# A change to a kernel

A Trainium2 kernel in raw Bass. Each change is traced through the code before it is run; then its result is given, and at the end why.

## The inputs

From the reference program:

~~~python
kernel_name = 'mk_xattn_ffn_d2_seqx_r8_77def8'
~~~

The reference program's inputs, by name, type and shape:

~~~text
x: float32 [4, 512, 128]
ctx_1024: float32 [4, 32, 128]
mask_BxS2_bk0: bool [4, 32]
L0_xattn_qkv_w: float32 [384, 128]
L0_xattn_qkv_b: float32 [384]
L0_xattn_sa_out_w: float32 [128, 128]
L0_xattn_sa_out_b: float32 [128]
L0_xattn_in_proj_w: float32 [384, 128]
L0_xattn_in_proj_b: float32 [384]
L0_xattn_mha_out_w: float32 [128, 128]
L0_xattn_mha_out_b: float32 [128]
L0_xattn_lin1_w: float32 [512, 128]
L0_xattn_lin1_b: float32 [512]
L0_xattn_lin2_w: float32 [128, 512]
L0_xattn_lin2_b: float32 [128]
L0_xattn_ln1_g: float32 [128]
L0_xattn_ln1_b: float32 [128]
L0_xattn_ln2_g: float32 [128]
L0_xattn_ln2_b: float32 [128]
L0_xattn_ln3_g: float32 [128]
L0_xattn_ln3_b: float32 [128]
L0_ffn_gate_w: float32 [128, 8]
L0_ffn_gate_b: float32 [8]
L0_ffn_w1: float32 [8, 128, 128]
L0_ffn_b1: float32 [8, 128]
L0_ffn_w2: float32 [8, 128, 128]
L0_ffn_b2: float32 [8, 128]
L1_xattn_ln_x_w: float32 [128]
L1_xattn_ln_x_b: float32 [128]
L1_xattn_ln_l_w: float32 [128]
L1_xattn_ln_l_b: float32 [128]
L1_xattn_Wq: float32 [128, 512]
L1_xattn_Wkv: float32 [128, 1024]
L1_xattn_q_scale: float32 [64]
L1_xattn_k_scale: float32 [64]
L1_xattn_Wo: float32 [512, 128]
L1_xattn_ln_o_w: float32 [128]
L1_xattn_ln_o_b: float32 [128]
L1_ffn_gate_weight: float32 [32, 128]
L1_ffn_e_score_correction_bias: float32 [32]
L1_ffn_experts_gate_up: float32 [32, 128, 128]
L1_ffn_experts_down: float32 [32, 128, 64]
L1_ffn_shared_gate_w: float32 [128, 128]
L1_ffn_shared_up_w: float32 [128, 128]
L1_ffn_shared_down_w: float32 [128, 128]
~~~

## The kernel

This version passes the check below. Parts that the changes do not touch are left out, as marked.

~~~python
from contextlib import ExitStack
import concourse.bass as bass
from concourse import mybir
F32, F16, BF16, U8 = mybir.dt.float32, mybir.dt.float16, mybir.dt.bfloat16, mybir.dt.uint8
ALU = mybir.AluOpType
ACT = mybir.ActivationFunctionType
AX = mybir.AxisListType
P = 128
B, S, M = 4, 512, 32
NT = S // P
H0, D0 = 8, 16
FF = 512
FC = FF // P
E0, K0 = 8, 2
H1, D1 = 8, 64
INNER = H1 * D1
PAIRS = H1 // 2
HG = P // M
E1, I1 = 32, 64
EP = E1 // 2
PLANES = EP + 1
NG, TG, K1 = 8, 4, 6
GS = E1 // NG
ROUTE_SCALE = 2.5
SIM_SCALE = 8.0
EPS = 1e-5
L2_EPS = 1e-12
SENT = -3.0e38
PICK = 3.0e38
MASKED = 1.0e30
EXP_ROOM = 80.0
WS = 2.0 ** 10
AS = 2.0 ** 6
DS = 1.0 / (WS * AS)
QS = 2.0 ** 8
LNS = (6, 2)
PARTS = 3
SLAB_A = [("ident", P), ("head_of_row", H0),
# ... lines 39 to 42 left out
SLAB_B = [("lin2T", FC * P), ("gate_w", E0), ("w2", E0 * P), ("Wo", PAIRS * P),
          ("route_wT", E1), ("downT", EP * P), ("sh_downT", P)]
SLAB_S = [("lin1T", FF), ("w1", E0 * P), ("Wk", INNER), ("Wv", INNER), ("Wq", INNER)]
SLAB_G = [("gateT", EP * P), ("upT", EP * P)]
SLAB_H = [("sh_gateT", P), ("sh_upT", P)]
ROWS = [("ln3_g", P), ("ln3_b", P), ("lno_w", P), ("lno_b", P), ("gate_b", E0), ("route_b", E1),
        ("qs_row", D1), ("ks_row", D1)]
LAYER0 = (["x_stats", "x_norm", "x_turn", "fold", "fold_back", "n1_norm", "n1_turn", "q0", "scores", "exp0",
           "probs", "probs_turn", "ca", "ca_back", "n2_norm", "n2_turn"] + [("lin1", k) for k in range(FC)] +
          ["lin2", "lin2_back", "n3_norm", "y_stats", "y_norm", "y_turn", "gate0", "comb0_turn"] +
          [("expert", e) for e in range(E0)] + ["moe_out", "moe_back", "lat_norm", "lat_turn"])
ATTN = []
for _g in range(H1 // HG):
    ATTN.append(("ctx", _g, 0))
    ATTN += [("own", _h, _kt) for _h in range(_g * HG, (_g + 1) * HG) for _kt in range(NT)]
NS = len(ATTN)
LAG = 2
TILES = [[("qk_rows", 0)], [], [("v_rows", 0), ("l2norm", 0)]]
for _k in range(1, NT):
    TILES += [[("halves", _k - 1), ("qk_rows", _k)], [("turn_A", _k - 1)],
              [("turn_B", _k - 1), ("v_rows", _k), ("l2norm", _k)]]
TILES += [[("halves", NT - 1)], [("turn_A", NT - 1)], [("turn_B", NT - 1)]]
PAIR_AT = [14, 23, 32, NS + LAG - 1]
LAYER1 = ([("attn", n) for n in range(NS + LAG + 2)] +
          ["wo", "wo_back", "no_norm", "z_stats", "z_norm", "z_turn", "route", "route_pick", "comb1_turn"] +
          [("ffn", p) for p in range(PLANES)] + ["ffn_out", "ffn_back"])
EARLY = [0, 0, 3, 4, 5, 5, 8, 9, 10, 11, 12, 15, 16, 18, 18, 21, 22, 23, 24, 25, 26, 27, 27, 28, 29, 32, 33, 36]
LATE = [("attn", NS + LAG), ("attn", NS + LAG + 1), "wo", "wo_back", "no_norm", "z_stats", "z_turn", "route",
        "route_pick", "route_pick", ("ffn", 0), ("ffn", 2)]
PROLOGUE = [("set_up", 0)]
for _step in LAYER0:
    PROLOGUE.append(_step)
    if _step in ("fold", "q0", "ca_back", "lin2"):
        PROLOGUE.append(("set_up", 1 + ("fold", "q0", "ca_back", "lin2").index(_step)))
def merged():
    at = {}
    def put(after, stream, steps):
        at.setdefault(after, []).extend((stream, s) for s in steps)
    experts = LAYER0.index(("expert", 0))
    for at_attn, step in zip(EARLY, LAYER0[:experts], strict=True):
        put(("attn", at_attn), 0, [step])
    for after, step in zip(LATE, LAYER0[experts:], strict=True):
        put(after, 0, [step])
    for p, steps in zip(range(3, PLANES), TILES[:-1], strict=True):
        put(("ffn", p), 2, steps)
    put("ffn_back", 2, TILES[-1])
    return [s for x in LAYER1 for s in [(1, x)] + at.get(x, [])]
BODY = merged()
def width(cols):
    return sum(n for _, n in cols)
def offsets(cols):
    at, out = 0, {}
    for name, n in cols:
        out[name] = (at, n)
        at += n
    return out
def two_layer_kernel(nc, x, ctx_in, mask, slab_a, slab_b, slab_s, slab_g, slab_h, rows, b2_in, sel0_in, sel1_in,
                     out):
    with ExitStack() as stack:
        def sb(name, shape, dt=F32):
            return stack.enter_context(nc.sbuf_tensor("s_" + name, shape, dt))
        def sem(name):
            return stack.enter_context(nc.semaphore(name))
        def sem2(name):
            return [sem(f"{name}_layer{hf}") for hf in range(2)]
        X0 = sb("X0", [P, NT * P])
        X = sb("X", [P, 2, NT * P])
        Y = sb("Y", [P, NT * P])
# ... lines 111 to 153 left out
        WA, WB = sb("WA", [P, width(SLAB_A)]), sb("WB", [P, width(SLAB_B)])
        RW = sb("RW", [P, width(ROWS)])
        WH = sb("WH", [P, width(SLAB_H)])
        halves = sb("halves", [P, 2, width(SLAB_S) + width(SLAB_G) + width(SLAB_H)], F16)
        WSP = vt[:, :, :, :].rearrange("p t a d -> p (t a d)")[:, 0:width(SLAB_S)]
        WG = big[:, :, :, :].rearrange("p k h s -> p (k h s)").bitcast(F32)[:, 0:width(SLAB_G)]
# ... lines 160 to 164 left out
        def W(name, k=None, n=P):
            return where[name] if k is None else where[name][:, k * n:(k + 1) * n]
        def W16(name, part, k=0, n=P):
            at = split_at[name][0] + k * n
            return halves[:, part, at:at + n]
        PIECES = [("lin1T", 0, FF), ("w1", 0, E0 * P), ("Wk", 0, INNER), ("Wv", 0, INNER), ("Wq", 0, INNER)]
# ... lines 171 to 176 left out
        b2 = sb("b2", [PARTS * E0, P])
        b2r = sb("b2r", [PARTS * E0, P])
        b2p = sb("b2p", [PARTS * E0, PARTS, P], BF16)
# ... lines 180 to 200 left out
        sqc, vctx, kcn = fr[:, 0, :], fr[:, 1, :], fr[:, 2, :]
        PS = stack.enter_context(nc.psum_tensor("PS", [P, 8, 512], F32))
        TR, MM, SA, SB_ = 0, 1, 2, 3
        def bank(hf, which):
            return PS[:, 4 * hf + which, :]
        ctx_loaded, wa_in, ws_in, wb_in, wg_in, small_in = (sem(n) for n in (
            "ctx_loaded", "wa_in", "ws_in", "wb_in", "wg_in", "small_in"))
        x_loaded, x0_free, y_ready, stored = (sem(n) for n in ("x_loaded", "x0_free", "y_ready", "stored"))
        su_pe, su_act, su_dve, su_pool = (sem(n) for n in ("su_pe", "su_act", "su_dve", "su_pool"))
        high_done, low_done = sem("high_done"), sem("low_done")
        dve_step, pool_step = sem("dve_step"), sem("pool_step")
        staged0, staged1 = sem("staged0"), sem("staged1")
        stats_ready, rstd_ready, nrm_ready, nrmT_psum, feat_ready, split_ready = (sem2(n) for n in (
            "stats_ready", "rstd_ready", "nrm_ready", "nrmT_psum", "feat_ready", "split_ready"))
        prod_psum, res_ready, resT_psum = (sem2(n) for n in ("prod_psum", "res_ready", "resT_psum"))
        q0_psum, q0_ready, score_psum, centred, exped, rec_ready, probs_ready, probT_psum, pT0_ready, pT1_ready = (
            sem(n) for n in ("q0_psum", "q0_ready", "score_psum", "centred", "exped", "rec_ready", "probs_ready",
                             "probT_psum", "pT0_ready", "pT1_ready"))
        lin1_psum, hid_ready = sem("lin1_psum"), sem("hid_ready")
        gate_psum, comb_ready, combT_psum, combT_ready = (sem2(n) for n in (
            "gate_psum", "comb_ready", "combT_psum", "combT_ready"))
        h_psum, w0_psum, relu_ready, gated, down_done, moe_ready = (sem(n) for n in (
            "h_psum", "w0_psum", "relu_ready", "gated", "down_done", "moe_ready"))
        x_moved = sem("x_moved")
        qk_psum, v_psum, sq_ready, ssq_ready, rn_ready, qk_used, low_ready = (sem(n) for n in (
            "qk_psum", "v_psum", "sq_ready", "ssq_ready", "rn_ready", "qk_used", "low_ready"))
        high_qk = sem("high_qk")
        v_ready, qT_psum, kA_psum, kB_psum, qT_ready, kA_ready, kB_ready = (sem(n) for n in (
            "v_ready", "qT_psum", "kA_psum", "kB_psum", "qT_ready", "kA_ready", "kB_ready"))
        sim_psum, exp_done, pv_done, head_psum, head_out, pair_ready = (sem(n) for n in (
            "sim_psum", "exp_done", "pv_done", "head_psum", "head_out", "pair_ready"))
        wo_ready, sig_ready = sem("wo_ready"), sem("sig_ready")
        g_psum, u_psum, w1_psum, silu_ready, u_gated, act_ready, ffn_down, ffn_ready = (sem(n) for n in (
            "g_psum", "u_psum", "w1_psum", "silu_ready", "u_gated", "act_ready", "ffn_down", "ffn_ready"))
        block = stack.enter_context(nc.Block())
        @block.sync
        def _(sp):
            def batch(dram, b):
                return dram[bass.ds(b, 1)].rearrange("o (p t) f -> p (o t f)", p=P)
# ... lines 240 to 242 left out
            sp.dma_start(WSP, slab_s).then_inc(ws_in, 16)
            sp.dma_start(RW[:, :], rows[0, :].partition_broadcast(P)).then_inc(small_in, 16)
            sp.dma_start(maskb[:, :], mask).then_inc(small_in, 16)
            sp.dma_start(b2[:, :], b2_in).then_inc(small_in, 16)
            sp.dma_start(sel0[:, :], sel0_in).then_inc(small_in, 16)
            sp.dma_start(sel1[:, :], sel1_in).then_inc(small_in, 16)
            sp.dma_start(WB[:, :], slab_b).then_inc(wb_in, 16)
            sp.dma_start(WG, slab_g).then_inc(wg_in, 16)
# ... lines 251 to 264 left out
        def _(pe):
            mm = nc.tensor.matmul
            def turn(dst, src):
                for t in range(NT):
                    last = nc.tensor.transpose(dst[:, t * P:(t + 1) * P], src[:, t * P:(t + 1) * P], ident)
                return last
            def mm3(dst, stat_parts, mov_parts, start=True, stop=True):
                mm(dst, stat_parts[0], mov_parts[0], start=start, stop=False)
                mm(dst, stat_parts[0], mov_parts[1], start=False, stop=False)
                return mm(dst, stat_parts[1], mov_parts[0], start=False, stop=stop)
            def set_up(part):
                if part == 0:
                    pe.wait_ge(ctx_loaded, 16)
                    pe.wait_ge(wa_in, 16)
                    nc.tensor.transpose(PS[:, 4, 0:P], ctx_tok, ident).then_inc(su_pe, 1)
                    mm(PS[:, 5, 0:P], W("sa_wv"), W("sa_oT"), start=True, stop=True).then_inc(su_pe, 1)
                    mm(PS[:, 6, 0:1], W("sa_oT"), W("sa_bv"), start=True, stop=True).then_inc(su_pe, 1)
                    pe.wait_ge(su_act, 1)
                    mm(PS[:, 7, 0:P], W("wkT"), memT, start=True, stop=True)
                    mm(PS[:, 7, P:2 * P], W("wvT"), memT, start=True, stop=True).then_inc(su_pe, 1)
                    pe.wait_ge(su_dve, 2)
                    nc.tensor.transpose(PS[:, 4, 0:P], ctx_nrm, ident).then_inc(su_pe, 1)
                elif part == 2:
                    pe.wait_ge(su_dve, 3)
                    pe.wait_ge(su_act, 2)
                    for k in range(2 * B):
                        last = mm(PS[:, 5 + k // 4, k % 4 * P:(k % 4 + 1) * P], Vb_all[:, k * P:(k + 1) * P],
                                  W("mha_oT"), start=True, stop=True)
                    last.then_inc(su_pe, 1)
                elif part == 3:
                    pe.wait_ge(ws_in, 16)
                    pe.wait_ge(su_act, 3)
                    mm(PS[:, 7, :], ctx_nT, W("Wk"), start=True, stop=True).then_inc(su_pe, 1)
                    mm(PS[:, 4, :], ctx_nT, W("Wv"), start=True, stop=True).then_inc(su_pe, 1)
                elif part == 4:
                    pe.wait_ge(small_in, 80)
                    pe.wait_ge(su_dve, 5)
                    pe.wait_ge(su_act, 4)
                    for s in range(2):
                        dst = PS[:, 5 + s, :].bitcast(F16).rearrange("p (h k) -> p h k", k=P)
                        for h in range(H1):
                            last = nc.tensor.transpose(dst[:, h, :], k16[:, h, s * D1:s * D1 + P], id16[:, :])
                    last.then_inc(su_pe, 1)
            def layer0(step, b):
                name, k = step if isinstance(step, tuple) else (step, 0)
                def tokens_to_features(n, turned, dst):
                    pe.wait_ge(nrm_ready[0], b * LNS[0] + n)
                    turn(bank(0, dst), nrm[:, 0, :]).then_inc(nrmT_psum[0], 1)
                def features_to_tokens(n):
                    pe.wait_ge(res_ready[0], b * 3 + n)
                    turn(bank(0, TR), res[:, 0, :]).then_inc(resT_psum[0], 1)
                if name == "x_turn":
                    tokens_to_features(1, 1, MM)
                elif name == "fold":
                    pe.wait_ge(feat_ready[0], b * 5 + 1)
                    pe.wait_ge(su_act, 2)
                    mm(bank(0, SA), foldT[:, :], feat[:, 0, :], start=True, stop=True).then_inc(prod_psum[0], 1)
                elif name == "fold_back":
                    features_to_tokens(1)
                elif name == "n1_turn":
                    tokens_to_features(2, 2, MM)
                elif name == "q0":
# ... lines 327 to 374 left out
                elif name == "comb0_turn":
                    pe.wait_ge(comb_ready[0], b + 1)
                    dst = bank(0, SB_).bitcast(BF16)
                    for t in range(NT):
                        last = nc.tensor.transpose(dst[0:PARTS * E0, t * P:(t + 1) * P],
                                                   part0[:, t, :, :].rearrange("p k e -> p (k e)"), idb[:, :])
                    last.then_inc(combT_psum[0], 1)
                elif name in ("expert", "moe_out"):
                    e = k if name == "expert" else E0
                    if e < E0:
                        if e == 0:
                            pe.wait_ge(split_ready[0], b * 3 + 2)
                            pe.wait_ge(low_done, 2)
                        if e >= 2:
                            pe.wait_ge(relu_ready, b * E0 + e - 1)
                        mm3(bank(0, (TR, MM)[e % 2]), [W16("w1", s, e) for s in range(2)],
                            [xh[:, :], xl[:, :]]).then_inc(h_psum, 1)
                    if e == 0:
                        pe.wait_ge(combT_ready[0], b + 1)
                        pe.wait_ge(su_dve, 7)
                        for s in range(PARTS):
                            mm(bank(0, SB_), b2p[:, s, :], comb0T[:, :], start=(s == 0), stop=False)
                    else:
                        pe.wait_ge(gated, b * E0 + e)
                        mm(bank(0, SB_), W("w2", e - 1), er[:, 2 + (e - 1) % 2, :], start=False, stop=(e == E0))\
                            .then_inc(down_done, 1)
                    if e < E0:
                        mm(bank(0, SA), sel0[:, e * P:(e + 1) * P], comb0T[:, :], start=True, stop=True)\
                            .then_inc(w0_psum, 1)
# ... lines 404 to 408 left out
            def tiles(step, b):
                name, k = step
                n = b * NT + k + 1
                lat = [z[:, k * P:(k + 1) * P] for z in (lath, latl)]
                def turn16(which, src, at):
                    dst = bank(0, which).bitcast(F16).rearrange("p (h k) -> p h k", k=P)
                    for h in range(H1):
                        last = nc.tensor.transpose(dst[:, h, :], src[:, h, at:at + P], id16[:, :])
                    return last
                if name == "qk_rows":
                    if k == 0:
                        pe.wait_ge(split_ready[0], b * 3 + 3)
                        pe.wait_ge(low_done, len(PIECES))
                    else:
                        pe.wait_ge(qk_used, n - 1)
                    mm3(bank(0, MM), lat, [W16("Wq", s, 0, INNER) for s in range(2)])
                    mm3(bank(0, SA), lat, [W16("Wk", s, 0, INNER) for s in range(2)]).then_inc(qk_psum, 1)
                elif name == "v_rows":
                    if k > 0:
                        pe.wait_ge(kA_ready, n - 1)
                    mm3(bank(0, SB_), lat, [W16("Wv", s, 0, INNER) for s in range(2)]).then_inc(v_psum, 1)
                elif name == "turn_A":
                    pe.wait_ge(low_ready, n)
                    if k > 0:
                        pe.wait_ge(kB_ready, n - 1)
                    turn16(TR, q16, 0).then_inc(qT_psum, 1)
                    pe.wait_ge(v_ready, n)
                    turn16(SB_, k16, 0).then_inc(kA_psum, 1)
                elif name == "turn_B":
                    pe.wait_ge(qT_ready, n)
                    turn16(TR, k16, D1).then_inc(kB_psum, 1)
            def layer1(step, b):
                name, k = step if isinstance(step, tuple) else (step, 0)
                def values(n):
                    kind, h, kt = ATTN[n]
                    pe.wait_ge(exp_done, b * NS + n + 1)
                    if kind == "ctx":
                        return
                    if kt == 0 and h >= 2:
                        pe.wait_ge(head_out, b * H1 + h - 1)
                    mm(bank(1, SA + h % 2), vt[:, kt, h // 2, D1 * (h % 2):D1 * (h % 2) + P], pr[:, kt, :],
                       start=(kt == 0), stop=False).then_inc(pv_done, 1)
                    if kt == NT - 1:
                        mm(bank(1, SA + h % 2), vc[:, h, :], pc[:, h // HG, :], start=False, stop=True)\
                            .then_inc(head_psum, 1)
# ... lines 454 to 515 left out
                        mm(bank(1, SB_), W("downT", p - 1) if p <= EP else W("sh_downT"),
                           fr[:, 2 + (p - 1) % 2, :], start=(p == 1), stop=(p == PLANES)).then_inc(ffn_down, 1)
                    if p < EP:
                        mm(bank(1, SA), sel1[:, p * P:(p + 1) * P], comb1T[:, :], start=True, stop=True)\
                            .then_inc(w1_psum, 1)
                elif name == "ffn_back":
                    pe.wait_ge(ffn_ready, b + 1)
                    turn(bank(1, TR), res[:, 1, :]).then_inc(resT_psum[1], 1)
            for step in PROLOGUE:
                set_up(step[1]) if step[0] == "set_up" else layer0(step, 0)
            for step in sum(TILES, []):
                tiles(step, 0)
            with pe.Fori(0, B - 1) as i:
                for stream, step in BODY:
                    (layer0, layer1, tiles)[stream](step, i if stream == 1 else i + 1)
            for step in LAYER1:
                layer1(step, B - 1)
        @block.scalar
        def _(act):
            def copy(dst, src, scale=1.0):
                return nc.scalar.activation(dst, src, ACT.Copy, scale=scale)
            def affine(dst, src, scale, bias):
                return nc.scalar.activation(dst, src, ACT.Identity, bias=bias, scale=scale)
            def set_up(part):
                if part == 0:
                    act.wait_ge(su_pe, 1)
                    copy(memT, PS[:, 4, 0:P]).then_inc(su_act, 1)
                    act.wait_ge(su_pe, 2)
                    copy(foldT[:, :], PS[:, 5, 0:P]).then_inc(su_act, 1)
                    act.wait_ge(su_pe, 5)
                    affine(ctx_nT, PS[:, 4, 0:P], W("lnx_w"), W("lnx_b")).then_inc(su_act, 1)
                elif part == 2:
                    act.wait_ge(su_pe, 6)
                    copy(Vp_all[:, :, :, :].rearrange("p b h c -> p (b h) c"),
                         PS[:, 5:7, :].rearrange("p a (h c) -> p (a h) c", c=P)).then_inc(su_act, 1)
                elif part == 3:
                    act.wait_ge(su_pe, 7)
                    nc.scalar.activation(sqc, PS[:, 7, :], ACT.Square).then_inc(su_act, 1)
                    act.wait_ge(su_pe, 8)
                    copy(vctx, PS[:, 4, :]).then_inc(su_act, 1)
            def split_high(n):
                nm, c0, cols = PIECES[n]
                if nm in dict(SLAB_G) or nm in dict(SLAB_H):
                    act.wait_ge(wg_in, 32)
                else:
                    act.wait_ge(ws_in, 16)
                at = split_at[nm][0] + c0
                copy(halves[:, 0, at:at + cols], W(nm)[:, c0:c0 + cols], WS).then_inc(high_done, 1)
            def layer0(step, b):
                name, k = step if isinstance(step, tuple) else (step, 0)
                def features_out(n, scale=None, bias=None, scaled_at=None, high=None):
                    act.wait_ge(nrmT_psum[0], b * 5 + n)
                    src, dst = bank(0, MM), feat[:, 0, :]
                    last = copy(dst, src) if scale is None else affine(dst, src, scale, bias)
                    if high is not None:
                        last = copy(high, src, AS) if scale is None else \
                            affine(high, src, scaled[:, scaled_at:scaled_at + 1],
                                   scaled[:, scaled_at + 1:scaled_at + 2])
                    last.then_inc(feat_ready[0], 1)
                if name == "x_turn":
                    features_out(1)
                elif name == "n1_turn":
                    features_out(2, W("ln1_g"), W("ln1_b"))
                elif name == "q0":
                    act.wait_ge(q0_psum, b + 1)
                    affine(q0T[:, :], bank(0, SA), 1.0, W("bq")).then_inc(q0_ready, 1)
                elif name == "exp0":
                    act.wait_ge(centred, b + 1)
                    nc.scalar.activation(sc, sc, ACT.Exp, scale=float(D0) ** -0.5).then_inc(exped, 1)
                elif name == "probs_turn":
                    act.wait_ge(probT_psum, b + 1)
                    copy(pT[:, 0, :], bank(0, SA)).then_inc(pT0_ready, 1)
                elif name == "n2_turn":
                    features_out(3, W("ln2_g"), W("ln2_b"), 0, xh[:, :])
                elif name == "lin1":
                    act.wait_ge(lin1_psum, b * FC + k + 1)
                    nc.scalar.activation(hT[:, k, :], bank(0, (SA, SB_, TR, MM)[k]), ACT.Relu,
                                         bias=W("lin1_b")[:, k:k + 1], scale=DS).then_inc(hid_ready, 1)
                elif name == "y_turn":
                    features_out(4, high=xh[:, :])
                elif name == "comb0_turn":
                    act.wait_ge(combT_psum[0], b + 1)
                    copy(comb0T[:, :], bank(0, SB_).bitcast(BF16)[0:PARTS * E0, 0:S]).then_inc(combT_ready[0], 1)
                elif name == "expert":
                    act.wait_ge(h_psum, b * E0 + k + 1)
                    if k >= 2:
                        act.wait_ge(gated, b * E0 + k - 1)
                    nc.scalar.activation(er[:, k % 2, :], bank(0, (TR, MM)[k % 2]), ACT.Relu,
                                         bias=W("b1")[:, k:k + 1], scale=DS).then_inc(relu_ready, 1)
                elif name == "moe_out":
                    act.wait_ge(down_done, b * E0 + E0)
                    copy(res[:, 0, :], bank(0, SB_)).then_inc(moe_ready, 1)
                elif name == "lat_turn":
                    features_out(5, W("lnl_w"), W("lnl_b"), 2, lath[:, :])
            def tiles(step, b):
                name, k = step
                n = b * NT + k + 1
                at = slice(k * P, (k + 1) * P)
                if name == "qk_rows":
                    act.wait_ge(qk_psum, n)
                    if k > 0:
                        act.wait_ge(ssq_ready, n - 1)
                    nc.scalar.activation(sq, PS[:, MM:SB_, :], ACT.Square).then_inc(sq_ready, 1)
                elif name == "v_rows":
                    act.wait_ge(v_psum, n)
                    v4 = bank(0, SB_).rearrange("p (a h d) -> p a h d", h=2, d=D1)
                    for hh in range(2):
                        last = copy(vt[:, k, :, 2 * hh * D1:(2 * hh + 1) * D1], v4[:, :, hh, :], DS)
                    last.then_inc(v_ready, 1)
                elif name == "turn_A":
                    act.wait_ge(qT_psum, n)
                    copy(qT[:, :, at], bank(0, TR).bitcast(F16).rearrange("p (h k) -> p h k", k=P))\
                        .then_inc(qT_ready, 1)
                    act.wait_ge(kA_psum, n)
                    copy(kA[:, :, at], bank(0, SB_).bitcast(F16).rearrange("p (h k) -> p h k", k=P))\
                        .then_inc(kA_ready, 1)
            def layer1(step, b):
# ... lines 633 to 667 left out
                elif name == "comb1_turn":
                    act.wait_ge(combT_psum[1], b + 1)
                    copy(comb1T[:, :], bank(1, SB_).bitcast(BF16)[0:PARTS * E1, 0:S]).then_inc(combT_ready[1], 1)
                elif name == "ffn":
                    act.wait_ge(g_psum, b * PLANES + k + 1)
                    if k >= 2:
                        act.wait_ge(act_ready, b * PLANES + k - 1)
                    nc.scalar.activation(fr[:, k % 2, :], bank(1, TR), ACT.Silu, scale=DS).then_inc(silu_ready, 1)
                elif name == "ffn_out":
                    act.wait_ge(ffn_down, b * PLANES + PLANES)
                    copy(res[:, 1, :], bank(1, SB_)).then_inc(ffn_ready, 1)
            for n, step in enumerate(PROLOGUE):
                set_up(step[1]) if step[0] == "set_up" else layer0(step, 0)
                if n % 2 and n // 2 < len(PIECES):
                    split_high(n // 2)
            for step in sum(TILES, []):
                tiles(step, 0)
            with act.Fori(0, B - 1) as i:
                for stream, step in BODY:
                    (layer0, layer1, tiles)[stream](step, i if stream == 1 else i + 1)
            for step in LAYER1:
                layer1(step, B - 1)
        @block.gpsimd
        def _(pool):
            g = nc.gpsimd
            steps = [0]
            def then(ins):
                steps[0] += 1
                ins.then_inc(pool_step, 1)
                pool.wait_ge(pool_step, steps[0])
            def set_up(part):
                if part == 0:
                    g.memset(mhalf[:, :], -0.5)
                    then(g.memset(eps_row[:, :], EPS))
                    pool.wait_ge(su_dve, 1)
                    then(g.tensor_scalar(ve[:, 1, 0:1], mv[:, 1, 0, 1:2], EPS, None, ALU.add))
                    g.tensor_tensor(rstd[:, 1, 0:1], ve[:, 1, 0:1], mhalf[:, 0:1], ALU.pow)\
                        .then_inc(su_pool, 1)
                elif part == 1:
                    for tile_ in (rt0, top0, grp, topg, cand, top1):
                        g.memset(tile_[:, :, :], SENT)
                elif part == 2:
                    g.memset(kc[:, :, :, :], 0.0)
                    then(g.memset(vc[:, :, :], 0.0))
                    for j in range(HG):
                        r = D1 * (1 - j % 2)
                        then(g.memset(vc[j * M:(j + 1) * M, j:H1:HG, r:r + D1], 1.0))
                elif part == 3:
                    pool.wait_ge(su_dve, 4)
                    then(g.tensor_tensor(nn[:, 0:H1], ssq[:, 0:H1], mhalf[:, 0:H1], ALU.pow))
                    g.tensor_scalar(rn[:, 0:H1], nn[:, 0:H1], 1.0 / L2_EPS, QS, ALU.min, ALU.mult)\
                        .then_inc(su_pool, 1)
                elif part == 4:
                    pool.wait_ge(su_dve, 6)
            def rsqrt_var(hf, b, n, twice=False):
                pool.wait_ge(stats_ready[hf], b * LNS[hf] + n)
                var = mv[:, hf, :, 1]
                then(g.tensor_tensor(ve[:, hf, :], var, eps_row[:, :], ALU.add))
                ins = g.tensor_tensor(rstd[:, hf, :], ve[:, hf, :], mhalf[:, 0:NT], ALU.pow)
                if twice:
                    then(ins)
                    then(g.tensor_tensor(tmp4[:, :], rstd[:, hf, :], rstd[:, hf, :], ALU.mult))
                    then(g.tensor_tensor(tmp4[:, :], tmp4[:, :], var, ALU.mult))
                    then(g.tensor_tensor(tmp4[:, :], tmp4[:, :], eps_row[:, :], ALU.add))
                    then(g.tensor_tensor(ve[:, hf, :], tmp4[:, :], mhalf[:, 0:NT], ALU.pow))
                    ins = g.tensor_tensor(rstd[:, hf, :], rstd[:, hf, :], ve[:, hf, :], ALU.mult)
                ins.then_inc(rstd_ready[hf], 1)
            def layer0(step, b):
                norms = {"x_stats": 1, "fold_back": 2, "ca_back": 3, "lin2_back": 4, "y_stats": 5, "moe_back": 6}
                if step in norms:
                    rsqrt_var(0, b, norms[step], twice=(step == "moe_back"))
                elif step == "exp0":
                    if isinstance(b, int):
                        pool.wait_ge(su_act, 4)
                    g.tensor_copy(Vp[:, :, :].rearrange("p h f -> p (h f)").unsqueeze(1),
                                  Vp_all[:, bass.ds(b, 1), :, :].rearrange("p o h f -> p o (h f)"))\
                        .then_inc(staged0, 1)
                elif step == "probs":
                    pool.wait_ge(rec_ready, b + 1)
                    p3 = sc.rearrange("p (g m) -> p g m", m=M)
                    g.tensor_tensor(p3, p3, hrec[:, :].unsqueeze(2).broadcast_to([P, NT * H0, M]), ALU.mult)\
                        .then_inc(probs_ready, 1)
            def tiles(step, b):
                name, k = step
                if name == "qk_rows":
                    pool.wait_ge(ssq_ready, b * NT + k + 1)
                    then(g.tensor_tensor(nn[:, :], ssq[:, :], mhalf[:, :], ALU.pow))
                    g.tensor_scalar(rn[:, :], nn[:, :], DS / L2_EPS, QS, ALU.min, ALU.mult).then_inc(rn_ready, 1)
                    then(g.tensor_copy(kc[:, :, k:H1:HG, k * M:(k + 1) * M].rearrange("p s g m -> p (s g) m")
                                       .unsqueeze(2),
                                       kc_all[:, :, k:H1:HG, bass.ds(b, 1), :].rearrange("p s g o m -> p (s g) o m")))
                    r = D1 * (k % 2)
                    then(g.tensor_copy(vc[k * M:(k + 1) * M, k:H1:HG, r:r + D1].unsqueeze(1),
                                       vc_all[k * M:(k + 1) * M, bass.ds(b, 1), :, :]))
                    if k == NT - 1:
                        g.tensor_copy(mb[:, :], mbias[:, bass.ds(b, 1)]).then_inc(staged1, 1)
            def layer1(step, b):
                name, k = step if isinstance(step, tuple) else (step, 0)
                if name == "wo_back":
                    rsqrt_var(1, b, 1)
                elif name == "z_stats":
                    rsqrt_var(1, b, 2)
            def end_of_pass():
                pool.wait_ge(pool_step, steps[0])
                pool.sem_clear(pool_step)
                steps[0] = 0
            for step in PROLOGUE:
                set_up(step[1]) if step[0] == "set_up" else layer0(step, 0)
            pool.wait_ge(low_done, len(PIECES))
            then(g.memset(vt[:, :, :, D1:2 * D1].rearrange("p t a d -> p (t a) d"), 1.0))
            for step in sum(TILES, []):
                tiles(step, 0)
            end_of_pass()
            with pool.Fori(0, B - 1) as i:
                for stream, step in BODY:
                    (layer0, layer1, tiles)[stream](step, i if stream == 1 else i + 1)
                end_of_pass()
            for step in LAYER1:
                layer1(step, B - 1)
        @block.vector
        def _(dve):
            v = nc.vector
            steps = [0]
            def then(ins):
                steps[0] += 1
                ins.then_inc(dve_step, 1)
                dve.wait_ge(dve_step, steps[0])
            def three_parts(parts, value, rest):
                then(v.tensor_copy(parts[0], value))
                then(v.tensor_tensor(rest, value, parts[0], ALU.subtract))
                then(v.tensor_copy(parts[1], rest))
                then(v.tensor_tensor(rest, rest, parts[1], ALU.subtract))
                return v.tensor_copy(parts[2], rest)
            def set_up(part):
                if part == 0:
                    dve.wait_ge(ctx_loaded, 16)
                    then(v.bn_stats(stat[:, 1, 0, :], ctx_tok))
                    v.bn_aggr(mv[:, 1, 0, :], stat[:, 1, 0, :]).then_inc(su_dve, 1)
                    dve.wait_ge(su_dve, 1)
                    dve.wait_ge(su_pool, 1)
                    v.tensor_scalar(ctx_nrm, ctx_tok, mv[:, 1, 0, 0:1], rstd[:, 1, 0:1],
                                    ALU.subtract, ALU.mult).then_inc(su_dve, 1)
                    dve.wait_ge(wa_in, 16)
                    v.tensor_copy(id16[:, :], ident)
                    v.tensor_copy(idb[:, :], ident)
                    at = offsets(SLAB_A)["ln2_g"][0]
                    v.tensor_scalar(scaled[:, :], WA[:, at:at + 4], AS, None, ALU.mult)
                    dve.wait_ge(su_pe, 3)
                    then(v.tensor_scalar(fold_b[:, :], PS[:, 6, 0:1], W("sa_b"), None, ALU.add))
                elif part == 1:
                    dve.wait_ge(su_pe, 4)
                    v.tensor_scalar(kT0, PS[:, 7, 0:P], W("bk"), None, ALU.add)
                    then(v.tensor_scalar(vT0, PS[:, 7, P:2 * P], W("bv"), None, ALU.add))
                    heads = W("head_of_row").unsqueeze(1).unsqueeze(3).broadcast_to([P, B, H0, M])
                    for src, dst in ((kT0, Kb_all[:, :, :].rearrange("p b (h m) -> p b h m", m=M)),
                                     (vT0, Vb_all.rearrange("p (b h m) -> p b h m", b=B, m=M))):
                        last = v.tensor_tensor(dst, src.rearrange("p (b m) -> p b m", m=M).unsqueeze(2).broadcast_to(
                            [P, B, H0, M]), heads, ALU.mult)
                    last.then_inc(su_dve, 1)
                elif part == 3:
                    dve.wait_ge(su_act, 5)
                    v.tensor_reduce(ssq[:, 0:H1], sqc.rearrange("p (h d) -> p h d", d=D1), AX.X, ALU.add)\
                        .then_inc(su_dve, 1)
                    dve.wait_ge(su_pool, 2)
                    k3 = kcn.rearrange("p (h d) -> p h d", d=D1)
                    then(v.tensor_tensor(k3, PS[:, 7, :].rearrange("p (h d) -> p h d", d=D1),
                                         rn[:, 0:H1].unsqueeze(2).broadcast_to([P, H1, D1]), ALU.mult))
                    v.tensor_copy(k16[:, :, 2 * D1:3 * D1], k3)
                    then(v.tensor_copy(k16[:, :, 0:D1], k3))
                    v.tensor_tensor(k16[:, :, D1:2 * D1], k3, k16[:, :, 0:D1], ALU.subtract).then_inc(su_dve, 1)
                    dve.wait_ge(su_act, 6)
                    vh = vctx.rearrange("p (h d) -> p h d", d=D1)
                    for b in range(B):
                        for j in range(HG):
                            v.tensor_copy(vc_all[j * M:(j + 1) * M, b, :, :], vh[b * M:(b + 1) * M, j:H1:HG, :])
                elif part == 4:
                    dve.wait_ge(small_in, 80)
                    then(v.tensor_tensor(qks_row[:, :], W("qs_row"), W("ks_row"), ALU.mult))
                    then(v.tensor_reduce(shift[:, :], qks_row[:, :], AX.X, ALU.max, apply_absolute_value=True))
                    then(v.tensor_scalar(shift[:, :], shift[:, :], SIM_SCALE, -EXP_ROOM, ALU.mult, ALU.add))
                    v.tensor_scalar(mbias[:, :], maskb[:, :], 1.0, MASKED, ALU.subtract, ALU.mult)
                    then(v.tensor_scalar(shift[:, :], shift[:, :], 0.0, -1.0, ALU.max, ALU.mult))
                    then(v.tensor_scalar(mbias[:, :], mbias[:, :], shift[:, :], None, ALU.add))
                    dve.wait_ge(su_pe, 9)
                    for s in range(2):
                        last = v.tensor_copy(kc_all[:, s, :, :, :].rearrange("p h b m -> p (h b m)"),
                                             PS[:, 5 + s, :].bitcast(F16))
                    last.then_inc(su_dve, 1)
                    three_parts([b2p[:, s, :] for s in range(PARTS)], b2[:, :], b2r[:, :]).then_inc(su_dve, 1)
                    dve.wait_ge(su_dve, 7)
            def end_of_pass():
                dve.wait_ge(dve_step, steps[0])
                dve.sem_clear(dve_step)
                steps[0] = 0
            def split_low(n):
                nm, c0, cols = PIECES[n]
                at = split_at[nm][0] + c0
                dve.wait_ge(high_done, n + 1)
                v.scalar_tensor_tensor(halves[:, 1, at:at + cols], W(nm)[:, c0:c0 + cols], WS,
                                       halves[:, 0, at:at + cols], ALU.mult, ALU.subtract).then_inc(low_done, 1)
            def by_tile(src):
                return [src[:, t * P:(t + 1) * P] for t in range(NT)]
            def stats(hf, src):
                for t in range(NT):
                    last = v.bn_stats(stat[:, hf, t, :], by_tile(src)[t])
                then(last)
                for t in range(NT):
                    last = v.bn_aggr(mv[:, hf, t, :], stat[:, hf, t, :])
                last.then_inc(stats_ready[hf], 1)
            def normalise(hf, b, n, src):
                dve.wait_ge(stats_ready[hf], b * LNS[hf] + n)
                dve.wait_ge(rstd_ready[hf], b * LNS[hf] + n)
                for t in range(NT):
                    last = v.tensor_scalar(nrm[:, hf, t * P:(t + 1) * P], by_tile(src)[t], mv[:, hf, t, 0:1],
                                           rstd[:, hf, t:t + 1], ALU.subtract, ALU.mult)
                last.then_inc(nrm_ready[hf], 1)
            def with_row(data, row, op):
                d3 = data.rearrange("p (t f) -> p t f", f=P)
                return v.tensor_tensor(d3, d3, W(row).unsqueeze(1).broadcast_to([P, NT, P]), op)
            def token_affine(hf, b, n, gain, base):
                dve.wait_ge(nrm_ready[hf], b * LNS[hf] + n)
                then(with_row(nrm[:, hf, :], gain, ALU.mult))
                return v.tensor_tensor(X[:, hf, :], base, nrm[:, hf, :], ALU.add)
            def add_residual(b, n, which, bias):
                dve.wait_ge(prod_psum[0], b * 3 + n)
                v.scalar_tensor_tensor(res[:, 0, :], bank(0, which), bias, feat[:, 0, :], ALU.add, ALU.add)\
                    .then_inc(res_ready[0], 1)
            def low_part(hf, dst, high, ready):
                dve.wait_ge(feat_ready[hf], ready)
                v.scalar_tensor_tensor(dst, feat[:, hf, :], AS, high, ALU.mult, ALU.subtract)\
                    .then_inc(split_ready[hf], 1)
            def pick(k, values, n, mx, top, hit):
                for t in range(NT):
                    last = v.max(mx[:, t, :], values[:, t, 0:n])
                then(last)
                then(v.tensor_copy(top[:, :, 0:k], mx[:, :, 0:k]))
                for t in range(NT):
                    last = v.match_replace(hit[:, t, 0:n + 8 - k], top[:, t, :], values[:, t, 0:n + 8 - k], PICK)
                then(last)
            def layer0(step, b):
                name, k = step if isinstance(step, tuple) else (step, 0)
                if name == "x_stats":
# ... lines 910 to 943 left out
                elif name == "lin1":
                    if k == 0:
                        if isinstance(b, int):
                            dve.wait_ge(small_in, 80)
                        with_row(X0[:, :], "ln3_b", ALU.add)
                elif name == "lin2":
# ... lines 950 to 986 left out
            def next_residual():
                then(v.tensor_copy(X[:, 1, :], X[:, 0, :]))
            def tiles(step, b):
                name, k = step
                n = b * NT + k + 1
                q3, k3 = (qk[:, a, :].rearrange("p (h d) -> p h d", d=D1) for a in range(2))
                if name == "qk_rows":
                    dve.wait_ge(sq_ready, n)
                    v.tensor_reduce(ssq[:, :], sq.rearrange("p a (h d) -> p (a h) d", d=D1), AX.X, ALU.add)\
                        .then_inc(ssq_ready, 1)
                elif name == "l2norm":
                    dve.wait_ge(rn_ready, n)
                    for a in range(2):
                        last = v.tensor_tensor(
                            (q3, k3)[a], bank(0, (MM, SA)[a]).rearrange("p (h d) -> p h d", d=D1),
                            rn[:, a * H1:(a + 1) * H1].unsqueeze(2).broadcast_to([P, H1, D1]), ALU.mult)
                    last.then_inc(qk_used, 1)
                elif name == "halves":
                    dve.wait_ge(qk_used, n)
                    if k > 0:
                        dve.wait_ge(kB_psum, n - 1)
                    v.tensor_copy(k16[:, :, 2 * D1:3 * D1], k3)
                    v.tensor_copy(k16[:, :, 0:D1], k3)
                    then(v.tensor_tensor(q3, q3, qks_row[:, :].unsqueeze(1).broadcast_to([P, H1, D1]), ALU.mult))
                    v.tensor_tensor(k16[:, :, D1:2 * D1], k3, k16[:, :, 0:D1], ALU.subtract)
                    then(v.tensor_copy(q16[:, :, 0:D1], q3))
                    v.tensor_tensor(q16[:, :, D1:2 * D1], q3, q16[:, :, 0:D1], ALU.subtract).then_inc(low_ready, 1)
                elif name == "turn_B":
                    dve.wait_ge(kB_psum, n)
                    v.tensor_copy(kB[:, :, k * P:(k + 1) * P], bank(0, TR).bitcast(F16).rearrange(
                        "p (h k) -> p h k", k=P)).then_inc(kB_ready, 1)
            s4 = sfc[:, :, :].rearrange("p t (g s) -> p t g s", s=GS)
            def layer1(step, b):
# ... lines 1020 to 1079 left out
                elif name == "ffn_back":
                    dve.wait_ge(resT_psum[1], b * 2 + 2)
                    last = isinstance(b, int) and b == B - 1
                    if last:
                        dve.wait_ge(stored, 16 * (B - 1))
                    v.tensor_tensor(Y[:, :], bank(1, TR), X[:, 1, :], ALU.add).then_inc(y_ready, 1)
                    if not last:
                        dve.wait_ge(y_ready, b + 1)
                        next_residual()
            for n, step in enumerate(PROLOGUE):
                set_up(step[1]) if step[0] == "set_up" else layer0(step, 0)
                if n % 2 and n // 2 < len(PIECES):
                    split_low(n // 2)
            for step in sum(TILES, []):
                tiles(step, 0)
            next_residual()
            end_of_pass()
            with dve.Fori(0, B - 1) as i:
                for stream, step in BODY:
                    (layer0, layer1, tiles)[stream](step, i if stream == 1 else i + 1)
                end_of_pass()
            for step in LAYER1:
                layer1(step, B - 1)
def kernel(**inputs):
# ... lines 1104 to 1109 left out
    def col(v):
        return np.ascontiguousarray(np.asarray(v).reshape(-1, P).T)
    def chunks(m):
        return m.reshape(-1, P, m.shape[1]).transpose(1, 0, 2).reshape(P, -1)
    qkv_w, qkv_b, in_w, in_b = (a["L0_xattn_" + n] for n in ("qkv_w", "qkv_b", "in_proj_w", "in_proj_b"))
    gu = a["L1_ffn_experts_gate_up"]
    part = {
        "ident": np.eye(P, dtype=f32),
        "head_of_row": (np.arange(P)[:, None] // D0 == np.arange(H0)[None]).astype(f32),
        "sa_b": col(a["L0_xattn_sa_out_b"]), "sa_bv": col(qkv_b[2 * P:]),
        "ln1_g": col(a["L0_xattn_ln1_g"]), "ln1_b": col(a["L0_xattn_ln1_b"]),
        "bq": col(in_b[:P]), "bk": col(in_b[P:2 * P]), "bv": col(in_b[2 * P:]),
# ... lines 1122 to 1148 left out
    arrays = {
        "x": a["x"], "ctx": a["ctx_1024"], "mask": np.tile(a["mask_BxS2_bk0"].T, (HG, 1)),
        **dict(zip(("slab_a", "slab_b", "slab_s", "slab_g", "slab_h"), slabs)),
        "rows": np.concatenate([part[n] for n, _ in ROWS])[None], "b2": np.tile(a["L0_ffn_b2"], (PARTS, 1)),
        "sel0": np.tile(sel0, (PARTS, 1)).astype(bf16), "sel1": np.tile(sel1, (PARTS, 1)).astype(bf16),
# ... lines 1154 to 1157 left out
    args = [nc.dram_tensor(k, v.shape, mybir.dt.from_np(v.dtype), kind="ExternalInput").ap()
            for k, v in arrays.items()]
    args.append(nc.dram_tensor("out", (B, S, P), F32, kind="ExternalOutput").ap())
# ... lines 1161 to 1163 left out
~~~

## The check

Each version is built for the chip and then run in the instruction-level simulator with its race detector on. The run must end, and the outputs must be finite and agree with the reference within bounds. A version can fail by a data race, a semaphore race, a deadlock, NaN or inf, wrong values, a read of memory that it has not written, or a refusal by the build. The simulator fills memory that was never written with NaN and refuses most reads of bytes that still belong to an earlier tile.

## Change 1, to the kernel above

~~~diff
--- before.py
+++ after.py
@@ -69,11 +69,13 @@
 EARLY = [0, 0, 3, 4, 5, 5, 8, 9, 10, 11, 12, 15, 16, 18, 18, 21, 22, 23, 24, 25, 26, 27, 27, 28, 29, 32, 33, 36]
 LATE = [("attn", NS + LAG), ("attn", NS + LAG + 1), "wo", "wo_back", "no_norm", "z_stats", "z_turn", "route",
         "route_pick", "route_pick", ("ffn", 0), ("ffn", 2)]
-PROLOGUE = [("set_up", 0)]
-for _step in LAYER0:
-    PROLOGUE.append(_step)
-    if _step in ("fold", "q0", "ca_back", "lin2"):
-        PROLOGUE.append(("set_up", 1 + ("fold", "q0", "ca_back", "lin2").index(_step)))
+BEHIND = {"fold": [("split", 0)], "n1_turn": [("set_up", 1)], "q0": [("set_up", 2)], "scores": [("split", 1)],
+          "n2_norm": [("set_up", 3)], ("lin1", 1): [("split", 2)], ("lin1", 2): [("split", 3)],
+          ("lin1", 3): [("set_up", 4)], "gate0": [("split", 4)],
+          ("expert", 0): [("split", 5)], ("expert", 1): [("split", 6)], ("expert", 2): [("split", 7)],
+          ("expert", 3): [("split", 8)], ("expert", 4): [("split", 9), ("split", 10)],
+          ("expert", 6): [("set_up", 5)]}
+PROLOGUE = [("set_up", 0)] + [s for step in LAYER0 for s in [step] + BEHIND.get(step, [])]
 def merged():
     at = {}
     def put(after, stream, steps):
@@ -207,6 +209,7 @@
             "ctx_loaded", "wa_in", "ws_in", "wb_in", "wg_in", "small_in"))
         x_loaded, x0_free, y_ready, stored = (sem(n) for n in ("x_loaded", "x0_free", "y_ready", "stored"))
         su_pe, su_act, su_dve, su_pool = (sem(n) for n in ("su_pe", "su_act", "su_dve", "su_pool"))
+        b2_ready = sem("b2_ready")
         high_done, low_done = sem("high_done"), sem("low_done")
         dve_step, pool_step = sem("dve_step"), sem("pool_step")
         staged0, staged1 = sem("staged0"), sem("staged1")
@@ -298,6 +301,7 @@
                     mm(PS[:, 4, :], ctx_nT, W("Wv"), start=True, stop=True).then_inc(su_pe, 1)
                 elif part == 4:
                     pe.wait_ge(small_in, 80)
+                elif part == 5:
                     pe.wait_ge(su_dve, 5)
                     pe.wait_ge(su_act, 4)
                     for s in range(2):
@@ -391,7 +395,7 @@
                             [xh[:, :], xl[:, :]]).then_inc(h_psum, 1)
                     if e == 0:
                         pe.wait_ge(combT_ready[0], b + 1)
-                        pe.wait_ge(su_dve, 7)
+                        pe.wait_ge(b2_ready, 1)
                         for s in range(PARTS):
                             mm(bank(0, SB_), b2p[:, s, :], comb0T[:, :], start=(s == 0), stop=False)
                     else:
@@ -522,7 +526,10 @@
                     pe.wait_ge(ffn_ready, b + 1)
                     turn(bank(1, TR), res[:, 1, :]).then_inc(resT_psum[1], 1)
             for step in PROLOGUE:
-                set_up(step[1]) if step[0] == "set_up" else layer0(step, 0)
+                if step[0] == "set_up":
+                    set_up(step[1])
+                elif step[0] != "split":
+                    layer0(step, 0)
             for step in sum(TILES, []):
                 tiles(step, 0)
             with pe.Fori(0, B - 1) as i:
@@ -676,10 +683,13 @@
                 elif name == "ffn_out":
                     act.wait_ge(ffn_down, b * PLANES + PLANES)
                     copy(res[:, 1, :], bank(1, SB_)).then_inc(ffn_ready, 1)
-            for n, step in enumerate(PROLOGUE):
-                set_up(step[1]) if step[0] == "set_up" else layer0(step, 0)
-                if n % 2 and n // 2 < len(PIECES):
-                    split_high(n // 2)
+            for step in PROLOGUE:
+                if step[0] == "set_up":
+                    set_up(step[1])
+                elif step[0] == "split":
+                    split_high(step[1])
+                else:
+                    layer0(step, 0)
             for step in sum(TILES, []):
                 tiles(step, 0)
             with act.Fori(0, B - 1) as i:
@@ -717,7 +727,7 @@
                     then(g.tensor_tensor(nn[:, 0:H1], ssq[:, 0:H1], mhalf[:, 0:H1], ALU.pow))
                     g.tensor_scalar(rn[:, 0:H1], nn[:, 0:H1], 1.0 / L2_EPS, QS, ALU.min, ALU.mult)\
                         .then_inc(su_pool, 1)
-                elif part == 4:
+                elif part == 5:
                     pool.wait_ge(su_dve, 6)
             def rsqrt_var(hf, b, n, twice=False):
                 pool.wait_ge(stats_ready[hf], b * LNS[hf] + n)
@@ -772,7 +782,10 @@
                 pool.sem_clear(pool_step)
                 steps[0] = 0
             for step in PROLOGUE:
-                set_up(step[1]) if step[0] == "set_up" else layer0(step, 0)
+                if step[0] == "set_up":
+                    set_up(step[1])
+                elif step[0] != "split":
+                    layer0(step, 0)
             pool.wait_ge(low_done, len(PIECES))
             then(g.memset(vt[:, :, :, D1:2 * D1].rearrange("p t a d -> p (t a) d"), 1.0))
             for step in sum(TILES, []):
@@ -828,6 +841,7 @@
                     dve.wait_ge(su_act, 5)
                     v.tensor_reduce(ssq[:, 0:H1], sqc.rearrange("p (h d) -> p h d", d=D1), AX.X, ALU.add)\
                         .then_inc(su_dve, 1)
+                elif part == 4:
                     dve.wait_ge(su_pool, 2)
                     k3 = kcn.rearrange("p (h d) -> p h d", d=D1)
                     then(v.tensor_tensor(k3, PS[:, 7, :].rearrange("p (h d) -> p h d", d=D1),
@@ -840,7 +854,9 @@
                     for b in range(B):
                         for j in range(HG):
                             v.tensor_copy(vc_all[j * M:(j + 1) * M, b, :, :], vh[b * M:(b + 1) * M, j:H1:HG, :])
-                elif part == 4:
+                    dve.wait_ge(small_in, 80)
+                    three_parts([b2p[:, s, :] for s in range(PARTS)], b2[:, :], b2r[:, :]).then_inc(b2_ready, 1)
+                elif part == 5:
                     dve.wait_ge(small_in, 80)
                     then(v.tensor_tensor(qks_row[:, :], W("qs_row"), W("ks_row"), ALU.mult))
                     then(v.tensor_reduce(shift[:, :], qks_row[:, :], AX.X, ALU.max, apply_absolute_value=True))
@@ -853,8 +869,6 @@
                         last = v.tensor_copy(kc_all[:, s, :, :, :].rearrange("p h b m -> p (h b m)"),
                                              PS[:, 5 + s, :].bitcast(F16))
                     last.then_inc(su_dve, 1)
-                    three_parts([b2p[:, s, :] for s in range(PARTS)], b2[:, :], b2r[:, :]).then_inc(su_dve, 1)
-                    dve.wait_ge(su_dve, 7)
             def end_of_pass():
                 dve.wait_ge(dve_step, steps[0])
                 dve.sem_clear(dve_step)
@@ -1086,10 +1100,13 @@
                     if not last:
                         dve.wait_ge(y_ready, b + 1)
                         next_residual()
-            for n, step in enumerate(PROLOGUE):
-                set_up(step[1]) if step[0] == "set_up" else layer0(step, 0)
-                if n % 2 and n // 2 < len(PIECES):
-                    split_low(n // 2)
+            for step in PROLOGUE:
+                if step[0] == "set_up":
+                    set_up(step[1])
+                elif step[0] == "split":
+                    split_low(step[1])
+                else:
+                    layer0(step, 0)
             for step in sum(TILES, []):
                 tiles(step, 0)
             next_residual()
~~~

### Trace

1. Hunks in order.
 - `PROLOGUE` is rebuilt from `BEHIND`: `set_up` 1 goes behind `n1_turn`, 2 stays behind `q0`, 3 goes behind `n2_norm`, 4 behind `("lin1", 3)`, 5 behind `("expert", 6)`. Eleven `("split", n)` steps get explicit places.
 - New semaphore `b2_ready`.
 - PE: part 4 keeps only the `small_in` wait; the `k16` transposes into banks 5 and 6 become part 5. `expert 0` waits `b2_ready` 1 instead of `su_dve` 7. The PE loop skips splits.
 - Act, Pool and DVE loops dispatch on the step; Pool's part 4 becomes part 5.
 - DVE: part 3 is cut after the `ssq` reduce. Part 4 gets the `kcn`, `k16`, `vc_all` work plus the `b2p` parts; part 5 gets `qks_row`, `shift`, `mbias`, `kc_all`. The closing `dve.wait_ge(su_dve, 7)` goes.

2. Dispatch. `step[0]` of a plain string is one character, so `"scores"` gives `"s"` and falls to `layer0`. Tuples such as `("lin1", 1)` are valid keys of `BEHIND`. `BODY` is built from `LAYER0`, not `PROLOGUE`, so the loop receives no split or set-up step.

3. Split count. The steps cover 0 to 10. `pe.wait_ge(low_done, len(PIECES))` ends only if `len(PIECES)` is 11. The rest of `PIECES` is left out; five entries are printed, and `gateT`, `upT`, `sh_gateT`, `sh_upT` remain. The old loop skipped numbers beyond the list, whereas a short list would now raise an index error. Nothing printed contradicts 11.

4. Counts of the set-up semaphores.
 - `su_pe`: part 0 gives 1 to 5, part 2 gives 6, part 3 gives 7 and 8, part 5 gives 9. DVE's `su_pe` 9 is now in part 5, which matches.
 - `su_act`: 1 to 3, then 4 in part 2, then 5 and 6 in part 3. DVE waits 5 in part 3 and 6 in part 4.
 - `su_dve`: 1, 2, then 3 in part 1, 4 in part 3, 5 at the last `k16` write in part 4, 6 at `kc_all` in part 5. Value 7 no longer exists, and its two printed waits are both removed. Pool's wait is for 6.
 - `su_pool`: 1 and 2, as before. Only DVE increments `su_dve`, so no foreign increment can meet a wait.

5. Does part 1, now behind `n1_turn`, come too late? PE part 2 waits `su_dve` 3, and part 2 still follows `q0`. `scores`, where `Kb_all` would be read, still follows part 2. Pool's memsets of `rt0` and `top0` now follow the second rstd, but precede the `ca_back` rsqrt that gives `rstd_ready[0]` 3, well before `gate0`. No consumer is overtaken.

6. Part 3 as a chain. Pool runs the `ca_back` rsqrt first, then waits `su_dve` 4. DVE runs `n2_norm` with that rstd, then part 3 waits `su_act` 5. Act waits `su_pe` 7; PE needs only `ws_in` and `su_act` 3. PE may overwrite bank 7 because its part 2 waited `su_dve` 3, behind DVE's reads of bank 7. Bank 4 was read by Act before `su_act` 3. The chain has no cycle.

7. Between parts 3 and 4, `n2_turn` and `lin1` run. Their printed PSUM operands are `bank(0, ...)`, banks 0 to 3, while the pending key product is in bank 7. `rn` is written by Pool at `su_pool` 2, and no other printed write of it comes before the tiles. `vctx` and `kcn` are planes of `fr`; the experts use `er`. The storage behind `fr`, `hT` and `er` is left out, so sharing between `fr` and `hT` cannot be formed here; the printed names differ.

8. `b2p`. Part 4 waits `small_in` 80, which is five loads of 16, so `b2` is complete. `three_parts` passes its first four instructions through `then`, and the last increments `b2_ready`. DVE starts in queue order, and the waits inside cover the same-engine reads that the Trainium skill says DRAIN alone does not make safe. PE's `pe.wait_ge(b2_ready, 1)` therefore covers all three parts.

9. What went with the old `su_dve` 7 wait on PE? It also put PE behind DVE's read of banks 5 and 6. The next PE writes there are in `layer1`, as `bank(1, MM)` and `bank(1, SA)`. Before those, PE executes `pe.wait_ge(split_ready[0], b * 3 + 3)` and, for later tiles, `qk_used`. DVE produces these after part 5 in its strict FIFO, as the Trainium skill describes that queue. The order is still there by another line.

10. DVE's own removed wait. `qks_row`, `shift` and `mbias` each reach a `then` before `su_pe` 9 is awaited. `vc_all` copies are followed by the `then` calls of `three_parts`. Pool reads `vc_all`, `kc_all` and `mbias` only after `pool.wait_ge(su_dve, 6)`, which is later than all of those writes.

11. Part 5 in the middle of the experts: a cycle? PE at expert 6 waits `relu_ready` 5 and `gated` 6, the latter from DVE's expert 5. It issues the weight matmul for expert 6, then part 5, needing `su_dve` 5 and `su_act` 4, both long reached. DVE finishes expert 6, then waits `su_pe` 9. PE gets to that increment without needing DVE's expert 6. Act has nothing in part 5. Bank 5 and 6 reads by Act ended at `su_act` 4. It closes.

12. `k16` now lives until expert 6. Tile `halves` rewrites it on DVE, but only after DVE has passed `su_pe` 9, so the transposes have read it.

13. Splits by hand. Split 0: Act waits `ws_in` and gives `high_done` 1; DVE waits 1 and gives `low_done` 1 before `lin1`. Split 1, behind `scores`, gives 2, and expert 0 waits 2. Split 5: Act does it right after expert 0, so DVE's wait for 6 is met; Act's expert 2 needs `gated` 1, which DVE gave before split 5. Splits 9 and 10 follow expert 4 and give 10 and 11. PE's first tile and Pool's `vt` memset wait all of them, so the slab bytes in `vt` and `big` outlive the later reads as far as printed writers go. PE's read of `Wk` and `Wv` in part 3 precedes `su_pe` 9, hence Pool's `su_dve` 6.

14. Weighing. No printed line leaves a race, missing count or cycle. The riskiest new access is the `layer1` matmul into banks 5 and 6 after the lost `su_dve` 7 wait, closed by `split_ready[0]` in the tiles. What remains is the unseen piece count and storage sharing. The forecast is a pass.

Verdict before the run: it passes the check (chance of passing: 83 in 100).

### Result

The version passed the check.

## Why change 1 passed

A near version deadlocked:

~~~text
DeadlockException: Deadlock detected!
simulate(): machine quiescent with 44 timeline(s) still parked — deadlock:
  core 0 I-227: parked on SemWait { wait: SyncWait { sync_type: semaphore, id: 114, ant_name: Some("b2_ready"), wait_mode: sem_ge_imm, wait_value: Some(1), wait_reg: None }, receive_overhead_ns: 29 }
  core 0 I-2366: parked on SemWait { wait: SyncWait { sync_type: semaphore, id: 159, ant_name: Some("h_psum"), wait_mode: sem_ge_imm, wait_value: Some(2), wait_reg: None }, receive_overhead_ns: 8 }
~~~

From that version to this one:

~~~diff
--- before.py
+++ after.py
@@ -855,5 +855,4 @@
                         for j in range(HG):
                             v.tensor_copy(vc_all[j * M:(j + 1) * M, b, :, :], vh[b * M:(b + 1) * M, j:H1:HG, :])
-                elif part == 4:
                     dve.wait_ge(small_in, 80)
                     three_parts([b2p[:, s, :] for s in range(PARTS)], b2[:, :], b2r[:, :]).then_inc(b2_ready, 1)
~~~

The easiest place to break was the new hand-over of `b2p`. Expert 0 on PE now waits `pe.wait_ge(b2_ready, 1)`, and the only increment is DVE's `three_parts([b2p[:, s, :] for s in range(PARTS)], b2[:, :], b2r[:, :]).then_inc(b2_ready, 1)`. In this version that line ends the single `elif part == 4:` branch of DVE's `set_up`, after the `vc_all` copies. `("set_up", 4)` stands behind `("lin1", 3)`, ahead of the experts, so the increment comes before PE needs it.

The near version differs only by a second `elif part == 4:` in front of `dve.wait_ge(small_in, 80)`. Python takes the first matching branch, so the second never ran: no `three_parts`, no increment. The message matches: I-227 is parked on `b2_ready` at value 1. I-2366 waits `h_psum` at 2; that is likely Act's expert 1, from `b * E0 + k + 1` with b = 0 and k = 1, behind PE, which stopped inside expert 0 after giving `h_psum` 1.

The rule comes from the code and the message: a wait needs an instruction that is really emitted to increment its semaphore. The old `su_dve` 7 was replaced on both sides. The near version was not run on a chip.

The trace in hindsight. The forecast was right. Step 8 decided it: it found the `b2_ready` increment in DVE's part 4, which step 1 had placed behind `("lin1", 3)`, with `small_in` 80 as five loads of 16. It did not ask whether the branch could be reached, which is where the near version failed, and step 14 named another access as the riskiest. 

The pass settles step 3: fewer than 11 pieces would fail on an index, and more than 11 would leave `low_done` short of `len(PIECES)`. For the simulator it also settles the storage doubt of step 7. Steps 3, 5, 7 and 13 rested partly on left-out lines: the end of `PIECES`, the reads of `Kb_all` in `scores`, the storage behind `fr`, `hT` and `er`, and PE's `lin1` waits.

To carry over. When set-up work is split into renumbered `elif part == n` branches and a wait moves to a new semaphore, check that the one increment lies in a branch that is reached, with no earlier branch of the same number, and that it comes before its waiter.
